# A change to a kernel

A Trainium2 kernel in raw Bass. Each change is traced through the code before it is run; then its result is given, and at the end why.

## The inputs

The reference program's inputs, by name, type and shape:

~~~text
x: float32 [4, 256, 256]
ctx_2048: float32 [4, 256, 256]
mask_Bx1xS2_ff0: float32 [4, 1, 256]
mask_BxSxS2_ff0: float32 [4, 256, 256]
L0_attn_Wq: float32 [256, 3072]
L0_attn_Wkv_a: float32 [256, 128]
L0_attn_kv_norm_w: float32 [64]
L0_attn_Wkv_b: float32 [64, 4096]
L0_attn_Wo: float32 [2048, 256]
L0_ffn_W: float32 [256, 256]
L0_ffn_gate_w: float32 [8, 256]
L0_ffn_A: float32 [8, 16, 256]
L0_ffn_B: float32 [8, 256, 16]
L1_attn_Wq: float32 [256, 2048]
L1_attn_Wk: float32 [256, 128]
L1_attn_Wv: float32 [256, 128]
L1_attn_Wo: float32 [2048, 256]
L1_xattn_Wq: float32 [256, 256]
L1_xattn_bq: float32 [256]
L1_xattn_Wkv: float32 [256, 512]
L1_xattn_bkv: float32 [512]
L1_xattn_Wp: float32 [256, 256]
L1_xattn_bp: float32 [256]
L1_ffn_lut: float32 [16]
L1_ffn_gate_idx: int32 [688, 256]
L1_ffn_up_idx: int32 [688, 256]
L1_ffn_down_idx: int32 [256, 688]
L2_attn_pre_norm_w: float32 [256]
L2_attn_w_a: float32 [256, 256]
L2_attn_w_i: float32 [256, 256]
L2_attn_w_v: float32 [256, 256]
L2_attn_out_proj_w: float32 [256, 256]
L2_attn_decay_bias: float32 [256]
L2_attn_ffn_norm_w: float32 [256]
L2_attn_w_gate_up: float32 [256, 2048]
L2_attn_w_down: float32 [1024, 256]
L2_xattn_w: float32 [256]
L2_xattn_u: float32 [256]
L2_ffn_gate_w: float32 [1024, 256]
L2_ffn_gate_b: float32 [1024]
L2_ffn_val_w: float32 [1024, 256]
L2_ffn_val_b: float32 [1024]
L2_ffn_out_w: float32 [256, 1024]
L2_ffn_out_b: float32 [256]
L3_attn_w_qkv: float32 [256, 768]
L3_attn_b_qkv: float32 [768]
L3_attn_w_out: float32 [256, 256]
L3_attn_b_out: float32 [256]
L3_xattn_wq: float32 [256, 256]
L3_xattn_bq: float32 [256]
L3_xattn_wk: float32 [256, 256]
L3_xattn_bk: float32 [256]
L3_xattn_wv: float32 [256, 256]
L3_xattn_bv: float32 [256]
L3_xattn_wo: float32 [256, 256]
L3_xattn_bo: float32 [256]
L3_ffn_W1: float32 [7, 256, 256]
L3_ffn_Wg: float32 [7, 256, 256]
L3_ffn_W2: float32 [7, 256, 256]
L3_ffn_Ws1: float32 [256, 256]
L3_ffn_Wsg: float32 [256, 256]
L3_ffn_Ws2: float32 [256, 256]
L3_ffn_gate_w: float32 [256, 7]
L3_ffn_gate_b: float32 [7]
L3_ffn_biases: float32 [7]
~~~

## The kernel

This version passes the check below. Parts that the changes do not touch are left out, as marked.

~~~python
import math
import numpy as np
import concourse.bass as bass
from concourse import mybir
from concourse.alu_op_type import AluOpType as ALU
ACT = mybir.ActivationFunctionType
AX = mybir.AxisListType
F32 = mybir.dt.float32
BF16 = mybir.dt.bfloat16
F16 = mybir.dt.float16
I16 = mybir.dt.int16
U8 = mybir.dt.uint8
I32 = mybir.dt.int32
U32 = mybir.dt.uint32
P = 128
NB, S, D = 4, 256, 256
TB = S // P
NT = NB * TB
CB = TB * D
KH = D // P
H = 16
# ... lines 22 to 29 left out
HD = D // H
# ... lines 31 to 38 left out
HG, GROUPS = 4, H // 4
# ... lines 40 to 43 left out
        self.sem, self.step, self.n, self.at = nc.alloc_semaphore(name), step, 0, {}
    def up(self, *key):
        self.n += self.step
        if key:
            self.at[key] = self.n
        return self.sem, self.step
    def all(self, *key):
        self.at[key] = self.n
    def now(self):
        return self.sem, self.n
# ... lines 54 to 65 left out
        if asked and all(x is MEET for x in asked.values()):
# ... lines 67 to 77 left out
def products(t, out, pairs, start=True, stop=True):
    n = len(pairs)
    for i, (lhs_t, rhs) in enumerate(pairs):
        ins = t.matmul(out, lhs_t, rhs, start=start and i == 0, stop=stop and i == n - 1)
    return ins
def turns(t, ident, moves):
    for out, src in moves:
        ins = t.transpose(out, src, ident[0:src.shape[0], 0:src.shape[0]])
    return ins
class Cut:
    def __init__(self, region, at=0):
        self.region, self.at = region, at
    def take(self, cols, dt=F32):
        words = cols if dt in (F32, I32, U32) else -(-cols // 2)
        r = self.region[:, self.at:self.at + words]
        self.at += words
        assert self.at <= self.region.shape[1], (self.at, self.region.shape)
        return r if dt == F32 else r.bitcast(dt)
# ... lines 96 to 99 left out
def build(nc, d, out):
    t, v, a, g, sp = nc.tensor, nc.vector, nc.scalar, nc.gpsimd, nc.sync
# ... lines 102 to 105 left out
    pair = [nc.alloc_psum_tensor(f"banks{i}{i + 1}", [P, 1024], F32) for i in (0, 2, 4)]
    rest_ = [nc.alloc_psum_tensor(f"bank{i}", [P, 512], F32) for i in range(6, 8)]
    banks = [Bank(x[:, c * 512:(c + 1) * 512]) for x in pair for c in range(2)] + [Bank(x) for x in rest_]
    wide = [x[:, :] for x in pair]
# ... lines 110 to 126 left out
    big_b = sb("big_b", 4096)
# ... lines 128 to 138 left out
    def views(n):
        ar = Cut(arena_a if n in (0, 3, 6, 9, 11) else arena_b)
        if n == 0:
            W["wkva"], W["knw"], W["rope_c"], W["rope_s"] = ar.take(KH * 128), ar.take(LORA), ar.take(TB * HR), ar.take(TB * HR)
            W["wq0"], W["wfo"], W["tri"], W["otb0"] = ar.take(KH * H * 128), ar.take(8 * D), ar.take(P, BF16), ar.take(1024)
            tmp = Cut(arena_b)
            W["wkb"], W["wqn"], W["wvb"], W["wo0"] = tmp.take(H * LORA), tmp.take(H * D), tmp.take(H * LORA), tmp.take(H * D)
# ... lines 146 to 152 left out
        if n == 3:
            W["wq3"], W["wkv3"], W["wo3"] = ar.take(KH * H * HD1), ar.take(KH * 2 * HD1), ar.take(H * D)
# ... lines 155 to 167 left out
        if n == 8:
# ... lines 169 to 172 left out
            tn = Cut(arena_a, 9300)
# ... lines 174 to 198 left out
        up = loaded[n].up if n in loaded else None
# ... lines 200 to 260 left out
        up = loaded[11].up
# ... lines 262 to 273 left out
    ts, vs, as_, gs = signal("tensor_steps"), signal("vector_steps"), signal("scalar_steps"), signal("gpsimd_steps")
# ... lines 275 to 351 left out
        for _ in range(n):
            yield MEET
    term, summed = signal("lut_terms"), signal("lut_sums")
    lut_cut = Cut(arena_b, 7168)
# ... lines 356 to 385 left out
        for _ in range(n):
# ... lines 387 to 403 left out
    class Attention:
        def __init__(self, s, dt, dv, scale, causal, outs=None, q_cols=0, depth=2, turned_in=None, turns_of=None):
            w, st = Cut(work), Cut(small)
# ... lines 407 to 511 left out
    def heads_product_tensor(A, m, blocks, weight):
# ... lines 513 to 516 left out
        for i in range(TB):
            ins = products(t, y.f[:, i * D:(i + 1) * D], [(o[:, i * P:(i + 1) * P], weight(m // 4, j)) for j, o in enumerate(blocks)])
# ... lines 519 to 528 left out
    l0x_nf, l0x_parts = big_b[:, 2048:4096], tiny[:, 36:40]
# ... lines 530 to 532 left out
    def l0_attention():
        s = "l0a"
        c = Cut(big_b)
        khat, kt_ = c.take(NB * TB * P), c.take(NB * S)
        c2 = Cut(big_a)
# ... lines 538 to 560 left out
        def tensor():
            def key_values(b):
                t.wait_ge(*(yield loaded[0], "all"))
                t.wait_ge(*(yield xt_of(s, b)))
                for i in range(TB):
                    ins = products(t, kv[b][:, i, :], [(lhs(xt, b * TB + i, k), W["wkva"][:, k * 128:(k + 1) * 128]) for k in range(KH)])
                ins.then_inc(*ts.up(s, "kv", b))
            def fold_queries(gg):
# ... lines 569 to 571 left out
                for i in range(HG):
                    h, hh = gg * HG + i, i % 2
                    ins = products(t, wq_bank[gg].f[hh * 64:(hh + 1) * 64, (i // 2) * D:(i // 2 + 1) * D],
# ... lines 575 to 580 left out
            def fold_output(gg):
                t.wait_ge(*(yield fold_o_in[gg], "all"))
                t.wait_ge(*(yield as_, s, "wq", gg))
                for i in range(HG):
                    h, hh = gg * HG + i, i % 2
                    ins = products(t, wo_bank[gg].f[hh * 64:(hh + 1) * 64, (i // 2) * D:(i // 2 + 1) * D],
                                   [(W["wvb"][:, h * LORA:(h + 1) * LORA], W["wo0"][:, h * D:(h + 1) * D])])
                ins.then_inc(*ts.up(s, "wo", gg))
            def turn_keys(b):
                t.wait_ge(*(yield gs, s, "khat", b))
                t.wait_ge(*(yield vs, s, "khat", b))
                turns(t, id_f, [(kv_bank(b)[:, 256 + i * P:256 + (i + 1) * P], khat[:, b * 256 + i * P:b * 256 + (i + 1) * P])
                                for i in range(TB)]).then_inc(*ts.up(s, "kt", b))
# ... lines 594 to 621 left out
            for n in range(UNITS + 8):
                if 0 <= n - 6 < UNITS:
                    yield from heads_tensor(A, n - 6, head_moves(n - 6))
                if n < UNITS and n % 2 == 0:
                    gg, b, _, m = unit(n)
                    for i in range(TB):
# ... lines 628 to 630 left out
                        products(t, bank.f, [(lhs(xt, b * TB + i, k), W["wq0"][:, gg * 1024 + k * 512:gg * 1024 + (k + 1) * 512])
# ... lines 632 to 645 left out
                if 0 <= n - 3 < UNITS:
# ... lines 647 to 649 left out
                    for hh in range(2):
                        if free := score_bank_free(A, u, hh, exped):
                            t.wait_ge(*(yield free))
                        for i in range(TB):
                            o = score_bank(u, hh)[:, A.ko[i]:A.ko[i] + A.kw[i]]
                            products(t, o, [(A.qt[u % 2][:, (hh * TB + i) * P:(hh * TB + i + 1) * P], kt_[:, b * S:b * S + A.kw[i]])], stop=False)
# ... lines 656 to 661 left out
        def vector():
            def context_piece(n):
# ... lines 664 to 666 left out
                to_fp8(W["ctx8"][:, c_], W["ctx"][:, c_], ctx_scale, big_b[:, 2048:2560], big_b[:, 2560:3072])
# ... lines 668 to 751 left out
        def scalar():
# ... lines 753 to 775 left out
            for b in range(NB):
                a.wait_ge(*(yield ts, s, "kt", b))
                a.copy(kt_[:, b * S:(b + 1) * S], kv_bank(b)[:, 256:512]).then_inc(*as_.up(s, "kt", b))
# ... lines 779 to 856 left out
    def cross_values_tensor(s, zs):
        t.wait_ge(*(yield loaded[4], "all"))
        for z in zs:
            k, c = z // 2, z % 2
            products(t, banks[4 + z].f, [(W["wkv4"][:, kk * 512 + D + k * P:kk * 512 + D + (k + 1) * P],
# ... lines 862 to 870 left out
    def cross_keys_tensor(s, b):
        t.wait_ge(*(yield loaded[4], "all"))
        for i in range(TB):
            ins = products(t, key_bank[b].f[:, i * D:(i + 1) * D], with_row(ctx_t, b, i, lambda k: W["wkv4"][:, k * 512:k * 512 + D], W["bk4"]))
# ... lines 875 to 878 left out
    def l0_cross():
# ... lines 880 to 887 left out
        def tensor():
# ... lines 889 to 896 left out
            for b in range(NB):
# ... lines 898 to 903 left out
                for i in range(TB):
                    ins = products(t, banks[4 + b].f[:, i * D:(i + 1) * D],
                                   [(lhs(xqt, b * TB + i, k), cq[:, b * CB + k * D:b * CB + (k + 1) * D]) for k in range(KH)], start=False, stop=i == TB - 1)
                ins.then_inc(*ts.up(s, b))
        def vector():
# ... lines 909 to 927 left out
            def rounded(b):
                c_ = slice(b * CB, (b + 1) * CB)
                to_fp8(xq[:, c_], l0x_nf[:, c_], scale, big_a[:, c_], big_b[:, c_])
# ... lines 931 to 1030 left out
    def l0_ffn():
        s = "l0f"
        GW = E0 * R0 + E0
        w = Cut(work)
# ... lines 1035 to 1039 left out
        def tensor():
            t.wait_ge(*(yield loaded[2], "all"))
            for b in range(NB):
                yield from norm_tensor(s, nf, low, [b])
                t.wait_ge(*(yield xt_of(s, b)))
                for i in range(TB):
                    ins = products(t, hb[b][:, i, :], [(lhs(xt, b * TB + i, k), W["ag2"][:, k * GW:(k + 1) * GW]) for k in range(KH)])
# ... lines 1047 to 1050 left out
            for b in range(NB + 1):
# ... lines 1052 to 1059 left out
                if b:
# ... lines 1061 to 1066 left out
                    for i in range(TB):
                        ins = products(t, banks[6 + c % 2].f[:, i * D:(i + 1) * D],
# ... lines 1069 to 1130 left out
    key_cut = Cut(arena_a, 8704 + NB * CB)
    key_scale, key_whole = [key_cut.take(64) for _ in range(NB)], [key_cut.take(512, I16) for _ in range(2)]
    sv, rv = tiny[:, 64:66], tiny[:, 66:68]
    value_cut = Cut(W["oc4"])
# ... lines 1135 to 1139 left out
    def whole_keys_vector():
        for b in range(NB):
            k_, s1, r1, ki = W["k4"][:, b * CB:(b + 1) * CB], key_scale[b][:, 0:32], key_scale[b][:, 32:64], key_whole[b % 2]
            v.tensor_reduce(s1, heads(k_), AX.X, ALU.max, apply_absolute_value=True).then_inc(*vs.up())
# ... lines 1144 to 1150 left out
            v.tensor_tensor(heads(ki), heads(k_), each(r1), ALU.mult).then_inc(*vs.up())
            yield None
            v.wait_ge(*vs.now())
            v.tensor_scalar(k_, ki, 127.0, -127.0, ALU.min, ALU.max).then_inc(*vs.up())
            yield None
            v.wait_ge(*vs.now())
            v.tensor_tensor(heads(k_), heads(k_), each(s1), ALU.mult).then_inc(*vs.up(L1X, "keys", b))
# ... lines 1158 to 1170 left out
    def l1_attention():
        s = "l1a"
        c = Cut(big_b)
        vt, kt = c.take(NB * TB * HD1), c.take(NB * S)
        nf, c2 = big_a[:, 0:NB * CB], Cut(big_a, NB * CB)
# ... lines 1176 to 1185 left out
        def tensor():
            t.wait_ge(*(yield loaded[3], "all"))
            for b in range(NB):
# ... lines 1189 to 1191 left out
                for i in range(TB):
                    ins = products(t, banks[2 + b].f[:, i * P:(i + 1) * P],
# ... lines 1194 to 1197 left out
                products(t, banks[6 + b % 2].f[:, 0:S],
# ... lines 1199 to 1201 left out
            for n in range(UNITS + 6):
                if 0 <= n - 4 < UNITS:
                    yield from heads_tensor(A, n - 4, head_moves(n - 4))
                if n < UNITS and n % 2 == 0:
                    gg, b, _, m = unit(n)
                    for hp in range(HG // 2):
# ... lines 1208 to 1210 left out
                        for i in range(2):
                            h = 2 * hp + i
                            ins = products(t, bank.f[:, i * S:(i + 1) * S],
# ... lines 1214 to 1218 left out
                if 0 <= n - 1 < UNITS:
# ... lines 1220 to 1222 left out
                    for hh in range(2):
                        if free := score_bank_free(A, u, hh, exped):
                            t.wait_ge(*(yield free))
                        for i in range(TB):
                            ins = products(t, score_bank(u, hh)[:, i * S:(i + 1) * S],
                                           [(qb[b % 2][:, (2 * p + hh) * S + i * P:(2 * p + hh) * S + (i + 1) * P], kt[:, b * S:(b + 1) * S])])
# ... lines 1229 to 1240 left out
            for b in range(NB):
                if b == 1:
                    yield from norm_vector(s, nf, None, [3])
                v.wait_ge(*(yield ts, s, "v", b))
                v.tensor_copy(vt[:, b * 256:(b + 1) * 256], banks[2 + b].f[:, 0:256]).then_inc(*vs.up())
            yield MEET
            back, keys = lut_vector(chunks), whole_keys_vector()
            for n in range(UNITS + 6):
                if 0 <= n - 2 < UNITS:
                    yield from sums_vector(A, n - 2)
                if 0 <= n - 4 < UNITS:
                    u = n - 4
                    yield from heads_vector(A, u, big_a[:, u // 2 % 2 * 1024 + u % 2 * 512:u // 2 % 2 * 1024 + u % 2 * 512 + 512], banks[6].f)
                if 0 <= n - 3 < UNITS:
                    yield from probability_turns_vector(A, n - 3)
                if 0 <= n - 1 < UNITS:
                    yield from maxima_vector(A, n - 1)
                if 0 <= n - 1 < UNITS:
                    yield from some(back, 2)
                if n >= 4:
                    yield from some(keys, 1)
                if 0 <= n - 6 and n % 2 == 0:
                    yield from heads_product_vector(A, (n - 6) // 2)
            yield MEET
        def scalar():
            yield from norm_scalar(s, nf, None, [3])
            for b in range(NB):
                a.wait_ge(*(yield ts, s, "k", b))
                a.copy(kt[:, b * S:(b + 1) * S], banks[6 + b % 2].f[:, 0:S]).then_inc(*as_.up(s, "k", b))
                if b == 0:
                    yield from turned_scalar(s, 3, by_batch)
            yield MEET
            for n in range(UNITS + 7):
                if n in (32, 34, 36):
                    yield from norm_scalar("l1x", l1x_nf, None, [(n - 32) // 2], both=True)
                if n in (34, 36, 38):
                    b = (n - 34) // 2
                    a.wait_ge(*(yield turned, "l1x", b))
                    a.copy(*copied_t(b, A.bank01["xt", b].f)).then_inc(*xt_a.up("l1x", b))
                if n < UNITS and n % 2 == 0:
                    _, b, _, m = unit(n)
                    for hp in range(HG // 2):
                        a.wait_ge(*(yield q_made, s, m, hp))
                        if m >= 2 and hp == 0:
                            a.wait_ge(*(yield scored, s, 2 * (m - 2) + 1, 1))
                        a.copy(qb[b % 2][:, hp * 512:(hp + 1) * 512], A.bank01["q", m, hp].f).then_inc(*q_lora.up(s, m, hp))
                if 0 <= n - 3 < UNITS:
                    yield from probability_turns_scalar(A, n - 3)
                if 0 <= n - 1 < UNITS:
                    yield from exponentials_scalar(A, n - 1)
                if n in (33, 35):
                    yield from whole_values_scalar((n - 33) // 2)
            yield MEET
        def gpsimd():
            yield from norm_gpsimd(s, [3])
            yield MEET
            back = lut_gpsimd(chunks)
            for n in range(UNITS + 6):
                if 0 <= n - 2 < UNITS:
                    yield from shares_gpsimd(A, n - 2)
                if 0 <= n - 1 < UNITS:
                    yield from some(back, 2)
                if n in (31, 33, 35):
                    yield from norm_gpsimd("l1x", [(n - 31) // 2])
            yield MEET
        def sync():
            yield MEET
            yield from lut_sync(chunks)
            yield MEET
        return tensor, vector, scalar, gpsimd, sync
    p_t_d = [signal(f"probabilities_t_by_dma{i}", 16) for i in range(6)]
    q_t_d = [signal(f"queries_t_by_dma{i}", 16) for i in range(2)]
    k_t_d = [signal(f"keys_t_by_dma{i}", 16) for i in range(H // 2)]
    LN255 = math.log(255.0)
    def l1_cross():
        s = "l1x"
        qx, kx = big_a.bitcast(BF16), big_b.bitcast(BF16)
        wk = Cut(work)
        vi = wk.take(NT * D, BF16)
        sq, nsq = wk.take(NT * H), wk.take(NT * H)
# ... lines 1321 to 1327 stand in the diff
        cq = Cut(arena_a, key_cut.at)
        qi = [cq.take(512, I16) for _ in range(NB)]
        kv = [W["k4"][:, b * CB:(b + 1) * CB] for b in range(NB)]
        cb = Cut(arena_a, c.at)
        eb, p8 = [cb.take(512, I16) for _ in range(6)], [cb.take(512, I16) for _ in range(6)]
        pt = [cb.take(1024, BF16) for _ in range(6)]
        vtf = W["vtf"]
        vq = vtf.bitcast(BF16)
        co = Cut(W["oc4"], value_cut.at)
        oc, ot = [co.take(D) for _ in range(2)], [co.take(D) for _ in range(2)]
        wp = [W["wp4"][:, j * D:(j + 1) * D] for j in range(KH)]
        N = H * NT
        items_tensor, items_vector, items_scalar, ffn_gpsimd, ffn_sync = l1_ffn()
        ALL_ITEMS = 2 * NB * NJ1
        def pairs(r, i):
            return r[:, i * D:(i + 1) * D].rearrange("p (r e c) -> p r e c", r=H // 2, e=2)
        def key_slots(i):
            return kx.rearrange("p (r i e s c) -> p i r e s c", r=H // 2, i=NT, e=2, s=4)[:, i]
        def query_slots(i):
            return qx.rearrange("p (i r e s c) -> p i r e s c", r=H // 2, i=NT, e=2, s=4)[:, i]
        def value_keys(c, z):
            first = c + z // 2 * 256 + z % 2
            return slice(first, first + 255, 2)
        def by_byte(r):
            return r.bitcast(U8).rearrange("p (j q e) -> p j e q", j=NT // 2, e=2)
        def at(n):
            return n // H, n % H
        def ended_at(n):
            return n // H if 0 <= n < N and n % H == H - 1 else None
        def last_bank(b):
            return 4 + b
        def batch_ended_at(n):
            i = ended_at(n)
            return i // TB if i is not None and i % TB and i // TB < NB - 1 else None
        def odd_bank(b):
            return 7
        def out_bank(i):
            return banks[6 + i % 2].f
        def tensor():
            def queries(b):
                t.wait_ge(*(yield xt_a, s, b))
                for i in range(TB):
                    ins = products(t, banks[4 + b].f[:, i * D:(i + 1) * D], with_row(xt, b, i, lambda k: W["wq4"][:, k * D:(k + 1) * D], W["bq4"]))
                ins.then_inc(*ts.up(s, "q", b))
            yield from queries(0)
            yield from norm_tensor(s, nf, last_bank, [3], by_scalar=True)
            yield from queries(1)
            yield from queries(2)
            yield from queries(3)
            for k in range(KH):
                t.wait_ge(*(yield vs, s, "values", k))
                for c in range(2):
                    z = 2 * k + c
                    turns(t, id_b, [(banks[z].h[:, i * P:(i + 1) * P], vq[:, value_keys(k * 2048 + c * 512, i)]) for i in range(4)]).then_inc(*ts.up(s, "vi", z))
            yield MEET
            for n in range(N + 14):
                if n < N:
# ... lines 1385 to 1397 stand in the diff
                    i, h = at(u)
                    t.wait_ge(*(yield gs, s, "whole", u))
                    if h == 0 and i >= 2:
                        t.wait_ge(*(yield added, s, i - 2))
                    if h == 0 and i >= 3 and i % 2:
                        t.wait_ge(*(yield xt_a, "l1f", (i - 3) // 2))
                    products(t, out_bank(i)[:, h * HD:(h + 1) * HD],
                             [(pt[u % 6][:, j * P:(j + 1) * P], vi[:, h * HD + j * D:h * HD + j * D + HD]) for j in range(NT)]).then_inc(*mixed.up(s, u))
                if (i := ended_at(n - 10)) is not None:
                    t.wait_ge(*(yield normed_o, s, i))
                    turns(t, id_f, [(out_bank(i)[:, D + j * P:D + (j + 1) * P], oc[i % 2][:, j * P:(j + 1) * P]) for j in range(KH)]).then_inc(*o_in_psum.up(s, i))
                if (i := ended_at(n - 12)) is not None:
                    t.wait_ge(*(yield o_t_a, s, i))
                    if i == 0:
                        t.wait_ge(*(yield as_, s, "weights"))
                    products(t, out_bank(i)[:, 0:D], [(ot[i % 2][:, j * P:(j + 1) * P], wp[j]) for j in range(KH)]).then_inc(*out_made.up(s, i))
                if (b := batch_ended_at(n - 19)) is not None:
                    yield from norm_tensor("l1f", big_a, odd_bank, [b], by_scalar=True)
                if n in (128, 132):
                    yield from some(items_tensor, 1)
            yield from some(items_tensor, ALL_ITEMS)
        def vector():
            def whole_queries(b):
                f = HD ** -0.5
                s1, r1 = sq[:, b * 32:(b + 1) * 32], key_scale[b][:, 32:64]
                v.wait_ge(*(yield ts, s, "q", b))
                v.tensor_reduce(s1, heads(banks[4 + b].f), AX.X, ALU.max, apply_absolute_value=True).then_inc(*vs.up())
                v.wait_ge(*vs.now())
                v.tensor_scalar(s1, s1, f / 127.0, 1e-8, ALU.mult, ALU.max).then_inc(*vs.up())
                v.wait_ge(*vs.now())
                v.reciprocal(r1, s1).then_inc(*vs.up())
                v.wait_ge(*vs.now())
                v.tensor_scalar(r1, r1, f, None, ALU.mult).then_inc(*vs.up())
                v.wait_ge(*vs.now())
                v.tensor_tensor(heads(qi[b]), heads(banks[4 + b].f), each(r1), ALU.mult).then_inc(*vs.up(s, "q", b))
            def first_rest(b):
                v.wait_ge(*(yield as_, s, "part", b, 0))
                for i in range(TB):
                    v.tensor_tensor(pairs(kr[b], i), pairs(kv[b], i), key_slots(b * TB + i)[:, :, :, 0, :], ALU.subtract).then_inc(*vs.up())
                vs.all(s, "rest", b)
            for i in range(NT):
                v.memset(key_slots(i)[:, :, :, 3, :], 0.0).then_inc(*vs.up())
            vs.all(s, "zero")
            yield from first_rest(0)
            yield from first_rest(1)
            yield from whole_queries(0)
            yield from first_rest(2)
            yield from first_rest(3)
            for k in range(KH):
                v.wait_ge(*(yield as_, s, "rounded", k))
                v.tensor_scalar(vq[:, k * 2048:k * 2048 + 1024], v16[k], 127.0, -127.0, ALU.min, ALU.max).then_inc(*vs.up(s, "values", k))
            for b in range(1, NB):
                yield from whole_queries(b)
            v.tensor_scalar(nsq, sq, -1.0, None, ALU.mult).then_inc(*vs.up())
            yield MEET
            for n in range(N + 14):
                if n < N:
                    z = n
                    v.wait_ge(*(yield scored, s, n))
                    v.tensor_reduce(mx[:, z:z + 1], wide[n % 3], AX.X, ALU.max).then_inc(*vs.up())
                    v.wait_ge(*vs.now())
                    v.tensor_scalar(mx[:, z:z + 1], mx[:, z:z + 1], nsq[:, z:z + 1], LN255, ALU.mult, ALU.add).then_inc(*neg_max.up(s, n))
                if (i := ended_at(n - 8)) is not None:
                    v.wait_ge(*(yield exped, s, n - 8))
                    v.reciprocal(rl[i % 2], ls[:, i * H:(i + 1) * H]).then_inc(*vs.up())
                    v.wait_ge(*vs.now())
                    v.wait_ge(*(yield mixed, s, n - 8))
                    if i >= 2:
                        v.wait_ge(*(yield o_in_psum, s, i - 2))
                    v.tensor_tensor(heads(oc[i % 2]), heads(out_bank(i)[:, 0:D]), each(rl[i % 2]), ALU.mult).then_inc(*normed_o.up(s, i))
                if (i := ended_at(n - 13)) is not None:
                    v.wait_ge(*(yield gs, s, "bias", i))
                    v.wait_ge(*(yield out_made, s, i))
                    x_i = x[:, i * D:(i + 1) * D]
                    v.tensor_tensor(x_i, out_bank(i)[:, 0:D], x_i, ALU.add).then_inc(*added.up(s, i))
                    v.wait_ge(*added.now())
                    v.bn_stats(stat[:, 6 * i:6 * i + 6], x_i).then_inc(*vs.up())
                    v.wait_ge(*vs.now())
                    v.bn_aggr(mv[:, 2 * i:2 * i + 2], stat[:, 6 * i:6 * i + 6]).then_inc(*vs.up())
                    if i % TB:
                        vs.all(s, "statistics", i // TB)
                if n in (131, 134):
                    yield from some(items_vector, 1)
            yield from some(items_vector, ALL_ITEMS)
        def scalar():
            def part(b, n):
                if n == 0:
                    a.wait_ge(*(yield vs, s, "keys", b))
                if n == 1:
                    a.wait_ge(*(yield vs, s, "rest", b))
                if n == 2:
                    a.wait_ge(*(yield gs, s, "rest", b))
                for i in range(TB):
                    a.copy(key_slots(b * TB + i)[:, :, :, n, :], pairs(kr[b] if n else kv[b], i)).then_inc(*as_.up())
                as_.all(s, "part", b, n)
            yield from norm_scalar(s, nf, None, [3], both=True)
            a.wait_ge(*(yield loaded[4], "all"))
            yield from part(0, 0)
            yield from part(1, 0)
            yield from turned_scalar(s, 3, last_bank)
            for b, n in ((0, 1), (2, 0), (1, 1), (3, 0), (0, 2), (2, 1), (1, 2), (3, 1), (2, 2), (3, 2)):
                yield from part(b, n)
            for z in range(2 * KH):
                k, c = z // 2, z % 2
                a.wait_ge(*(yield ts, s, "vi", z))
                a.copy(vi.rearrange("p (i f) -> p i f", i=NT)[:, c * 4:c * 4 + 4, k * P:(k + 1) * P],
                       banks[z].h[:, 0:512].rearrange("p (i f) -> p i f", i=4)).then_inc(*as_.up(s, "vi", z))
            for k in range(KH):
                a.activation(wp[k], wp[k], ACT.Identity, scale=sv[:, k:k + 1]).then_inc(*as_.up(s, "weights"))
            yield MEET
            for n in range(N + 11):
                if (b := batch_ended_at(n - 17)) is not None:
                    a.wait_ge(*(yield q_t_d[b % 2], s, b))
                    yield from norm_scalar("l1f", big_a, None, [b], both=True)
                if (b := batch_ended_at(n - 20)) is not None:
                    yield from turned_scalar("l1f", b, odd_bank)
                if n < N:
                    a.wait_ge(*(yield neg_max, s, n))
                    if n >= 6:
                        a.wait_ge(*(yield p_t_d[n % 6], s, n - 6))
                    a.activation(eb[n % 6].bitcast(U8), wide[n % 3], ACT.Exp, bias=mx[:, n:n + 1], scale=sq[:, n:n + 1],
                                 accum_out=ls[:, n:n + 1]).then_inc(*exped.up(s, n))
                if (i := ended_at(n - 10)) is not None:
                    a.wait_ge(*(yield o_in_psum, s, i))
                    if i >= 2:
                        a.wait_ge(*(yield out_made, s, i - 2))
                    a.copy(ot[i % 2], out_bank(i)[:, D:2 * D]).then_inc(*o_t_a.up(s, i))
                if n in (130, 133):
                    yield from some(items_scalar, 1)
            yield from norm_scalar("l1f", big_a, None, [3], both=True)
            yield from some(items_scalar, ALL_ITEMS)
        def gpsimd():
            yield from norm_gpsimd(s, [3])
            def second_rest(b):
                g.wait_ge(*(yield as_, s, "part", b, 1))
                for i in range(TB):
                    g.tensor_tensor(pairs(kr[b], i), pairs(kr[b], i), key_slots(b * TB + i)[:, :, :, 1, :], ALU.subtract).then_inc(*gs.up())
                gs.all(s, "rest", b)
            def spread(b):
                g.wait_ge(*(yield vs, s, "q", b))
                for i in range(TB):
                    g.tensor_scalar(query_slots(b * TB + i), pairs(qi[b], i).rearrange("p r e (o c) -> p r e o c", o=1).broadcast_to([P, H // 2, 2, 4, HD]),
                                    127.0, -127.0, ALU.min, ALU.max).then_inc(*gs.up())
                gs.all(s, "spread", b)
            yield from second_rest(0)
            yield from second_rest(1)
            yield from spread(0)
            yield from second_rest(2)
            yield from second_rest(3)
            yield MEET
            for b in range(1, NB):
                yield from spread(b)
            for n in range(N):
                g.wait_ge(*(yield p_t_d[n % 6], s, n))
                if n >= 6:
# ... lines 1553 to 1558 stand in the diff
                if (b := batch_ended_at(n - 8)) is not None:
# ... lines 1560 to 1566 stand in the diff
            sp.wait_ge(*(yield gs, s, "spread", 0))
            turn_queries(0)
            sp.wait_ge(*(yield vs, s, "zero"))
            sp.wait_ge(*(yield as_, s, "part", NB - 1, 2))
            for pr in range(3):
                turn_keys(pr)
            yield MEET
            for pr in range(3, H // 2):
                turn_keys(pr)
            for n in range(N):
                i, h = at(n)
                if h == 4 and i + 1 < NT:
# ... lines 1579 to 1584 stand in the diff
                    sp.wait_ge(*(yield gs, s, "whole", n - 6))
                sp.dma_start(p8[n % 6].rearrange("p (j q) -> p j q", j=NT // 2), eb[n % 6], transpose=True).then_inc(*p_t_d[n % 6].up(s, n))
            sp.wait_ge(*(yield added, s, NT - 1))
            yield from ffn_sync()
        return tensor, vector, scalar, gpsimd, sync
    hid_gate, hid_up = signal("gates_projected"), signal("ups_projected")
    silued, gated_ = signal("gates_silued"), signal("hidden_gated")
    h_in_psum, h_t_v, h_t_a = signal("hidden_turned"), signal("hidden_t_by_vector"), signal("hidden_t_by_scalar")
    down_made = signal("down_products")
    class Gated:
        def __init__(self, s, per, groups, gates, ups, pieces, hid, down, batch, turned, emptied, pair=None):
            self.pair = pair or (lambda q: (2 * (q % 3), [(gated_, s, q - 3)] if q >= 3 else []))
            self.s, self.per, self.groups, self.n = s, per, groups, per * groups
            self.gates, self.ups, self.pieces, self.hid, self.down = gates, ups, pieces, hid, down
            self.batch, self.turned, self.emptied = batch, turned, emptied
        def hidden(self, q):
            g, m = q // self.per, q % self.per
            return self.hid[g % len(self.hid)][:, m * 512:(m + 1) * 512]
    def of_batch(b, k):
        return xt[:, k * NB * S + b * S:k * NB * S + (b + 1) * S]
    def gated_tensor(F, between):
        for q in range(F.n + 1):
            if q < F.n:
                g = q // F.per
                b = F.batch(g)
                if q % F.per == 0:
                    t.wait_ge(*(yield F.turned(b)))
                pair, free = F.pair(q)
                for done in free:
                    t.wait_ge(*(yield done))
                for c, w_ in enumerate(F.gates(q)):
                    ins = products(t, banks[pair].f[0:w_(0).shape[1], c * S:(c + 1) * S], [(w_(k), of_batch(b, k)) for k in range(KH)])
                ins.then_inc(*hid_gate.up(F.s, q))
                for c, w_ in enumerate(F.ups(q)):
                    ins = products(t, banks[pair + 1].f[0:w_(0).shape[1], c * S:(c + 1) * S], [(w_(k), of_batch(b, k)) for k in range(KH)])
                ins.then_inc(*hid_up.up(F.s, q))
            if q and q % F.per == 0:
                g = q // F.per - 1
                t.wait_ge(*(yield gated_, F.s, q - 1))
                t.wait_ge(*(yield F.emptied(g)))
                hid = F.hid[g % len(F.hid)]
                for i in range(TB):
                    ins = products(t, banks[6 + g % 2].f[:, i * D:(i + 1) * D],
                                   [(hid[r, j * S + i * P:j * S + (i + 1) * P], w_) for j, (r, w_) in enumerate(F.down(g))])
                ins.then_inc(*down_made.up(F.s, g))
            yield from between(q)
    def gated_vector(F, evacuate, between, soon=False):
        def evacuated(q):
            if q > F.per and (q - 1) % F.per == 0:
                g = (q - 1) // F.per - 1
                v.wait_ge(*(yield down_made, F.s, g))
                yield from evacuate(g)
        for q in range(F.n + 2):
            if soon:
                yield from evacuated(q)
            if q < F.n:
                pair = F.pair(q)[0]
                o, up = F.hidden(q), banks[pair + 1].f
                v.wait_ge(*(yield silued, F.s, q))
                v.wait_ge(*(yield hid_up, F.s, q))
                for cols, _, r in F.pieces(q):
                    ins = v.tensor_tensor(o[r, cols], o[r, cols], (banks[pair].f if r.start else up)[r, cols], ALU.mult)
                ins.then_inc(*gated_.up(F.s, q))
            yield from between(q)
            if not soon:
                yield from evacuated(q)
    def gated_scalar(F, between):
        for q in range(F.n + 2):
            if q < F.n:
                g = q // F.per
                a.wait_ge(*(yield hid_gate, F.s, q))
                if g >= len(F.hid) and q % F.per == 0:
                    a.wait_ge(*(yield down_made, F.s, g - len(F.hid)))
                for cols, src, dst in F.pieces(q):
                    ins = a.activation(F.hidden(q)[dst, cols], banks[F.pair(q)[0]].f[src, cols], ACT.Silu)
                ins.then_inc(*silued.up(F.s, q))
            yield from between(q)
    def nothing(q):
        yield from ()
    TERNARY = "l2f"
# ... lines 1665 to 1724 left out
    def l1_ffn():
# ... lines 1726 to 1746 left out
        def pair(q):
            return 2 * ((q + 2) % 3), [(gated_, s, q - 3)] if q >= 3 else [(exped, "l1x", H * NT - 3 + q)]
        F = Gated(s, NJ1 // 2, NB, gates, ups, pieces, [big_b[:, i * NJ1 * S:(i + 1) * NJ1 * S] for i in range(2)], down, lambda g: g,
# ... lines 1750 to 1798 left out
    def l2_attention():
        s = "l2a"
        nf = rec_nf
        states = big_b[:, 0:NB * KH * S]
        c = Cut(arena_b)
        buf = [[c.take(512), c.take(512), c.take(512), c.take(512), big_b[:, 2048 + 512 * i:2560 + 512 * i]] for i in range(NB)]
# ... lines 1805 to 1820 left out
        def projected(j, b, bank):
            for k2 in range(KH):
                ins = products(t, bank.f[:, k2 * S:(k2 + 1) * S],
                               [(W["wa6"][:, j * 512 + k * D + k2 * P:j * 512 + k * D + (k2 + 1) * P], of_batch(b, k)) for k in range(KH)])
            ins.then_inc(*ts.up(s, "aiv", b, j))
        def tensor():
# ... lines 1827 to 1852 left out
            for b in range(NB):
# ... lines 1854 to 1859 left out
                for i in range(TB):
                    ins = products(t, banks[6 + b % 2].f[:, i * D:(i + 1) * D],
# ... lines 1862 to 2049 left out
    cut_a, cut_b, cut_c = Cut(arena_b, 4096), Cut(big_a, NB * CB), Cut(work, 2560)
    wkv_buf = [[*(cut_a.take(KH * (S + 1)) for _ in range(3)), *(cut_b.take(512) for _ in range(4))],
               [*(cut_c.take(KH * (S + 1)) for _ in range(3)), *(cut_c.take(512) for _ in range(4))]]
    wkv_rest = [[work[:, 512 * (b + 1):512 * (b + 2)], big_b[:, at:at + 512], big_b[:, at + 512:at + 1024]]
# ... lines 2054 to 2063 left out
    def wkv_maxima(b):
        on, _, _, r, _, _, _ = wkv_buf[b % 2]
        kt = seg(xt)[:, :, b * S:(b + 1) * S]
# ... lines 2067 to 2072 left out
        for k in range(KH):
            v.tensor_tensor_scan(nxt(on)[:, k], seg(wseg)[:, k], kt[:, k], BIG, ALU.add, ALU.max).then_inc(*vs.up())
        v.wait_ge(*vs.now())
        for k in range(KH):
            v.scalar_tensor_tensor(seg(r)[:, k], prev(on)[:, k], W["wu7"][:, k:k + 1], kt[:, k], ALU.add, ALU.subtract).then_inc(*vs.up())
        vs.all(WKV, "less", b)
    def wkv_first_sums(b):
        _, _, qn, _, e2, a2, _ = wkv_buf[b % 2]
# ... lines 2081 to 2086 left out
        _, pn, qn, _, _, a2, f = wkv_buf[b % 2]
# ... lines 2088 to 2114 left out
        _, _, _, _, e2, a2, f = wkv_buf[b % 2]
# ... lines 2116 to 2124 left out
        d2, _, d4 = wkv_rest[b]
# ... lines 2126 to 2135 left out
        _, _, _, r, e2, a2, f = wkv_buf[b % 2]
# ... lines 2137 to 2242 left out
    whole, whole_t = big_b[:, 2048:3072].bitcast(BF16), big_b[:, 0:1024].bitcast(BF16)
# ... lines 2244 to 2259 left out
    mask_cut = Cut(arena_b, 8448)
# ... lines 2261 to 2264 left out
    def l2_ffn():
# ... lines 2266 to 2268 left out
        c = Cut(big_a, NB * CB)
        gq, vq, oq = W["tn8"]
        hq = [c.take(HID2, BF16), big_b[:, 3072:3584].bitcast(BF16), big_b[:, 3584:4096].bitcast(BF16)]
        rnd = [c.take(HID2, I16) for _ in range(2)]
        c = Cut(work)
        tw = [c.take(512, BF16) for _ in range(4)]
        c2 = Cut(arena_a, 4096)
# ... lines 2276 to 2278 left out
        def tensor():
# ... lines 2280 to 2283 left out
            for n in range(NT + 3):
                if n < NT:
                    for z in range(2):
# ... lines 2287 to 2289 left out
                        for c_ in range(2):
# ... lines 2291 to 2293 left out
                            products(t, banks[2 * z + c_].f,
# ... lines 2295 to 2304 left out
                if 0 <= n - 3 < NT:
# ... lines 2306 to 2310 left out
                    for c_ in range(2):
                        t.wait_ge(*(yield h_t_a, s, i, c_))
                        ins = products(t, banks[6 + b % 2].f[:, i % TB * D:(i % TB + 1) * D],
# ... lines 2314 to 2425 left out
    class Narrow:
        def __init__(self, A, s_, qx, kx, tmp, qt):
            self.A, self.s_, self.qx, self.kx, self.tmp, self.qt = A, s_, qx, kx, tmp, qt
# ... lines 2429 to 2443 left out
    def parts_scalar(N, m, n):
        cur, q5 = N.current(m, n), slots(N.qx[m % 2])
# ... lines 2446 to 2452 left out
    def parts_gpsimd(N, m, n):
        cur, t3 = N.current(m, n), N.current(m, 1)
        q5, k5 = slots(N.qx[m % 2]), slots(N.kx[m % 2])
# ... lines 2456 to 2459 left out
    def narrow_turns_sync(N, m):
# ... lines 2461 to 2464 left out
        for z, x_ in enumerate((N.qx, N.kx)):
# ... lines 2466 to 2499 left out
    cross_xq = big_b[:, 2560:3584].bitcast(BF16)
    cross_tmp = [big_b[:, 3584 + i * D:3584 + (i + 1) * D] for i in range(2)]
    cross_dq, cross_iv = tiny[:, 48:56], tiny[:, 56:64]
    cross_cut = Cut(arena_a, 4096)
# ... lines 2504 to 2527 left out
    def cross_weights_tensor(A, n):
# ... lines 2529 to 2531 left out
        products(t, bank.f[:, 0:D], [(ones, cross_dg)])
# ... lines 2533 to 2539 left out
    narrow_cut = Cut(big_a, NB * CB)
    narrow_qx, narrow_kx = [narrow_cut.take(1024, BF16) for _ in range(2)], [narrow_cut.take(1024, BF16) for _ in range(2)]
    narrow_cut = Cut(big_b)
# ... lines 2543 to 2565 left out
    def cross_project_tensor(m):
# ... lines 2567 to 2574 left out
        for i in range(TB):
            products(t, bank.f[:, i * 192:i * 192 + 64],
                     [(lhs(cross_xqt, b * TB + i, k), cross_wqt[0][:, gg * 64 + k * D:gg * 64 + k * D + 64]) for k in range(KH)])
            ins = products(t, bank.f[:, i * 192 + 64:(i + 1) * 192],
# ... lines 2579 to 2607 left out
    def l3_attention():
# ... lines 2609 to 2617 left out
        def qkv_tensor(m):
# ... lines 2619 to 2624 left out
            for i in range(TB):
                ins = products(t, bank.f[:, i * 192:(i + 1) * 192],
# ... lines 2627 to 2666 left out
        def out_tensor(b):
# ... lines 2668 to 2671 left out
            for i in range(TB):
                ins = products(t, y.f[:, i * D:(i + 1) * D], [(ot[b % 2][:, gg * S + i * P:gg * S + (i + 1) * P], W["wo9"][:, gg * D:(gg + 1) * D])
# ... lines 2674 to 2812 left out
    def l3_cross():
# ... lines 2814 to 2817 left out
        c = Cut(lut_w, 1024)
# ... lines 2819 to 2893 left out
        def out_tensor(b):
# ... lines 2895 to 2897 left out
            for i in range(TB):
                ins = products(t, bank.f[:, i * D:(i + 1) * D],
# ... lines 2900 to 3036 left out
    def l3_ffn():
        s = "l3f"
        w = Cut(work)
# ... lines 3040 to 3060 left out
        F = Gated(s, 1, len(order), lambda q: weights(0, q), lambda q: weights(D, q), lambda q: BOTH, [big_b[:, i * 512:(i + 1) * 512] for i in range(4)],
                  lambda g: [(ALL, W["w11b"][:, expert(g) * 512 + k * D:expert(g) * 512 + (k + 1) * D]) for k in range(KH)],
                  lambda g: order[g][0], lambda b: (xt_a, s, b), emptied, pair)
        def tensor():
            def later(q):
# ... lines 3066 to 3069 left out
                if q == 4:
                    t.wait_ge(*(yield xt_a, s, 3))
                    for i in range(NT):
                        ins = products(t, lb[:, i, 0:NE3], [(lhs(xt, i, k), W["gw11"][:, k * NE3:(k + 1) * NE3]) for k in range(KH)])
# ... lines 3074 to 3160 left out
def layouts(i):
# ... lines 3162 to 3173 left out
    wq = i["L0_attn_Wq"].reshape(D, H, NOPE + ROPE)
    r["L0_wqn"] = wq[:, :, :NOPE].transpose(2, 1, 0).reshape(NOPE, H * D)
# ... lines 3176 to 3181 left out
    wb = i["L0_attn_Wkv_b"].reshape(LORA, H, NOPE + VDIM)
    r["L0_wkb"] = wb[:, :, :NOPE].transpose(2, 1, 0).reshape(NOPE, H * LORA)
    r["L0_wvb"] = wb[:, :, NOPE:].transpose(2, 1, 0).reshape(VDIM, H * LORA)
# ... lines 3185 to 3200 left out
    down, up = i["L1_ffn_down_idx"].T, i["L1_ffn_up_idx"].T
    down = np.concatenate([down[:-64], np.zeros((NJ1 * P - INTER, D), down.dtype), down[-64:]], 0)
# ... lines 3203 to 3243 left out
~~~

## The check

Each version is built for the chip and then run in the instruction-level simulator with its race detector on. The run must end, and the outputs must be finite and agree with the reference within bounds. A version can fail by a data race, a semaphore race, a deadlock, NaN or inf, wrong values, a read of memory that it has not written, or a refusal by the build. The simulator fills memory that was never written with NaN and refuses most reads of bytes that still belong to an earlier tile.

## Change 1, to the kernel above

~~~diff
--- before.py
+++ after.py
@@ -1321,7 +1321,9 @@
         mx, ls, rl = wk.take(NT * H), wk.take(NT * H), [wk.take(H) for _ in range(2)]
         c = Cut(arena_a)
         kt = [c.take(NT * P, BF16) for _ in range(H // 2)]
-        qt_ = [c.take(H // 2 * P, BF16) for _ in range(2)]
+        qt_ = c.take(H // 2 * P, BF16)
+        cz = Cut(big_b)
+        beside_zeros = [[cz.take(H // 2 * P, BF16) for _ in range(2)] for _ in range(2)]
         ca = Cut(arena_a, c.at)
         nf = l1x_nf
         kr = [ca.take(512) for _ in range(NB)]
@@ -1385,13 +1387,18 @@
                     i, h = at(n)
                     r = slice(64 * (h % 2), 64 * (h % 2) + 64)
                     if h == 0:
-                        t.wait_ge(*(yield q_t_d[i % 2], s, i))
+                        t.wait_ge(*(yield (gs, s, "zeros", i) if i else (q_t_d[0], s, 0)))
                     if i == 0 and h % 2 == 0:
                         t.wait_ge(*(yield k_t_d[h // 2], s))
                     if n >= 3:
                         t.wait_ge(*(yield exped, s, n - 3))
+                    if i == 0:
+                        q_, k_ = qt_[r, h // 2 * P:(h // 2 + 1) * P], kt[h // 2][r, :]
+                    else:
+                        q_, k_ = beside_zeros[i % 2][h % 2][:, h // 2 * P:(h // 2 + 1) * P], kt[h // 2]
+                        products(t, wide[n % 3][:, 0:512], [(q_, k_[:, 0:512])])
                     for c in range(2):
-                        ins = products(t, wide[n % 3][:, c * 512:(c + 1) * 512], [(qt_[i % 2][r, h // 2 * P:(h // 2 + 1) * P], kt[h // 2][r, c * 512:(c + 1) * 512])])
+                        ins = products(t, wide[n % 3][:, c * 512:(c + 1) * 512], [(q_, k_[:, c * 512:(c + 1) * 512])])
                     ins.then_inc(*scored.up(s, n))
                 if 0 <= n - 7 < N:
                     u = n - 7
@@ -1553,6 +1560,14 @@
                     g.wait_ge(*(yield mixed, s, n - 6))
                 g.tensor_scalar(pt[n % 6].rearrange("p (j e q) -> p j e q", j=NT // 2, e=2), by_byte(p8[n % 6]), 1.0, 0.0,
                                 ALU.mult, ALU.add).then_inc(*gs.up(s, "whole", n))
+                if n % H == 8 and n // H + 1 < NT:
+                    i = n // H + 1
+                    g.wait_ge(*(yield q_t_d[i % 2], s, i))
+                    for e in range(2):
+                        g.wait_ge(*gs.now())
+                        g.memset(beside_zeros[i % 2][e][64 * (1 - e):64 * (2 - e), :], 0.0).then_inc(*gs.up())
+                    gs.all(s, "zeros", i)
+                    g.wait_ge(*gs.now())
                 if n % H == 4:
                     x_i = x[:, n // H * D:(n // H + 1) * D]
                     g.tensor_tensor(x_i, x_i, W["bp4"], ALU.add).then_inc(*gs.up(s, "bias", n // H))
@@ -1560,7 +1575,8 @@
                     yield from norm_gpsimd("l1f", [b])
             yield from ffn_gpsimd()
         def turn_queries(i):
-            sp.dma_start(qt_[i % 2].rearrange("p (r q) -> p r q", r=H // 2), qx[:, i * 1024:(i + 1) * 1024], transpose=True).then_inc(*q_t_d[i % 2].up(s, i))
+            for to in beside_zeros[i % 2] if i else [qt_]:
+                sp.dma_start(to.rearrange("p (r q) -> p r q", r=H // 2), qx[:, i * 1024:(i + 1) * 1024], transpose=True).then_inc(*q_t_d[i % 2].up(s, i))
         def turn_keys(pr):
             sp.dma_start(kt[pr].rearrange("p (i c) -> p i c", i=NT), kx[:, pr * 1024:(pr + 1) * 1024], transpose=True).then_inc(*k_t_d[pr].up(s))
         def sync():
@@ -1579,6 +1595,9 @@
                     sp.wait_ge(*(yield gs, s, "spread", (i + 1) // TB))
                     if i:
                         sp.wait_ge(*(yield scored, s, i * H - 1))
+                    else:
+                        for pr in range(4):
+                            sp.wait_ge(*(yield k_t_d[pr], s))
                     turn_queries(i + 1)
                 sp.wait_ge(*(yield exped, s, n))
                 if n >= 6:
~~~

### Trace

1. Hunks in order.
 - Allocation: `qt_` becomes one buffer in `arena_a`. `beside_zeros` is four BF16 buffers cut from `big_b`. Everything cut at `c.at` moves down.
 - Tensor: the wait at h == 0 changes. For i >= 1 the operands cover 128 partitions, and one additional product goes to `wide[n % 3][:, 0:512]`.
 - GpSimd: at n % 16 == 8 there is a wait on `q_t_d`, two memsets, and a new key `"zeros", i`.
 - `turn_queries`: two transposes for i >= 1.
 - Sync: waits on `k_t_d[0..3]` before queries 1.

2. Space. `H // 2 * P` is 1024 BF16, or 512 words. `beside_zeros[0]` is big_b words 0..1023 and `beside_zeros[1]` is 1024..2047. `kt` takes 8 * 512 = 4096 words of `arena_a`, and `qt_` takes 4096..4607, so `c.at` falls from 5120 to 4608. Nothing grows in `arena_a`.

3. Do the moved buffers land on live bytes? `kr` is now 4608..6655. From `vt[:, b * 256:...]`, HD1 is 128, so `wq3`, `wkv3`, `wo3` occupy 0..4095, 4096..4607 and 4608..8703. The newly covered words 4608..5119 are the first part of `wo3`. The old `kr` at 5120 also lay in `wo3`. The first writer is Vector in `first_rest`, after its last `heads_product_vector` of l1a. That helper's body is left out, but it consumes the product whose matmuls read `wo3`, and its results come after them.

4. `eb` becomes 4608..6143, `p8` 6144..7679, `pt` 7680..10751. `eb[0]` overlaps `kr`. Its write waits `neg_max`, which follows `scored`, then `k_t_d`, then the sync wait on `"part", NB - 1, 2`. All readers of `kr` lie before that wait. `p8` and `pt` follow `exped` and `p_t_d`. The end of `pt` at 10752 no longer reaches `key_scale`, which is a smaller overlap than before.

5. Is big_b free when queries 1 arrive? `kx` fills all 4096 words, and `turn_keys(pr)` reads words pr * 512 to pr * 512 + 511. Words 0..2047 are therefore pr 0..3. Sync at n = 4, i = 0 executes `sp.wait_ge(*(yield k_t_d[pr], s))` for pr 0..3 before the new DMAs. The Trainium skill's DMA page says that two DMAs through the same engine are not ordered and that the completion semaphore gives the order; these waits supply that. `turn_keys(4..7)` reads 2048..4095, disjoint from the buffers. The direct readers of `key_slots`, `first_rest` and `second_rest`, lie before `"part", 3, 2`, as do the copies. The memset of slot 3 is covered by `"zero"`.

6. Buffer reuse. Sync i = 1, n = 20 writes queries 2 into `beside_zeros[0]`; keys 0 and 1 there were already awaited. Sync i = 2, n = 36 writes queries 3 into `beside_zeros[1]` after `scored, 31`, the last reader of queries 1. The last trip, i = 6, n = 100, writes queries 7 after `scored, 95`, the last of queries 5. Parity and wait agree. The memsets of queries i - 2 precede those matmuls through the zeros wait.

7. Semaphore totals. `turn_queries` contains no yield, so both ups happen together and the key holds the later total. `q_t_d[0]` is 16 for i = 0, then 48, 80, 112. `q_t_d[1]` is 32, 64, 96, 128. Two DMAs share one semaphore in flight. Could the wait pass on a mixture? The value awaited is the sum of both, so all 32 increments are needed. A third pair cannot be in flight: queries 3 follow `scored, 31`, which follows zeros 1, which follows `q_t_d[1]` at 32. The same argument covers queries 2 after `scored, 15`. Scalar's `q_t_d[b % 2], s, b` thus means that every read of `qx` for b (one for b = 0, two after) has ended before `norm_scalar("l1f", ...)` rewrites big_a. For batch 3, Scalar is already past `scored` of n = 127.

8. Memset halves. e = 0 clears partitions 64..127 and keeps 0..63. e = 1 clears 0..63 and keeps 64..127. The tensor code takes `beside_zeros[i % 2][h % 2]`, while the i = 0 slice `r` is 64 * (h % 2) onward. Each head keeps its own rows, and the other head's key rows meet zero. The keys are finite after transposition, so those terms are exactly zero. Every partition is written by DMA before the memset, so no unwritten NaN enters.

9. Is the memset ordered against the DMA and the matmul? GpSimd waits `q_t_d[i % 2], s, i`, then `gs.now()`, then clears each half, and `gs.all(s, "zeros", i)` names the count after both. The Tensor wait at h == 0 is on that count, so it sees the DMA half transitively. `gs.now()` also stops earlier pool steps from leaving the count ambiguous. Both memsets are SBUF writes, which GpSimd may make.

10. `yield (gs, s, "zeros", i) if i else (q_t_d[0], s, 0)` yields one tuple either way, the same form as other waits. For i = 0 the key exists from `turn_queries(0)`.

11. Deadlock. Take i = 1. GpSimd reaches zeros 1 after `whole, 8`, which needs `p_t_d` for 8, hence `exped, 8`, and `mixed, 2`. Tensor issues `mixed, 2` in trip 9, before trip 16. Queries 1 are issued by sync at n = 4 and need `spread, 0`, the keys and, from sync's earlier trips, `exped` 0..3. Sync then needs `exped` and `whole, n - 6`, all earlier. For i = 7, zeros come after n = 104 and Tensor wants them at 112. It issued `mixed, 98` in trip 105. Queries 7 at sync n = 100 need `spread, 3`, completed before the GpSimd loop, and `scored, 95`. Tensor's trip 111 wants `whole, 104`, which precedes zeros 7 on GpSimd. There is no cycle.

12. The additional product starts and stops its own group in the first bank of `wide[n % 3]`, then the c = 0 product starts again and overwrites. The value is not doubled, since `start` defaults to True. TensorE matmuls write PSUM in program order (PSUM page), and both use the same rows. Readers of the bank wait `scored`, incremented by the later c = 1 product. The bank was freed by `exped, n - 3`, awaited before all three.

13. Operand shapes: stationary [128, 128], moving [128, 512], one bank of output. `qt_[r, ...]` matches `kt[h // 2][r, :]`. The query transposes' destinations are BF16, 128 partitions, starting at multiples of 2048 bytes within `arena_a` and `big_b`, and all transposes are from SP, so a single transposing stream remains.

14. End of the phase: l1_ffn places hidden buffers in big_b from word 0. Can silu overwrite zeros buffers still being read? Tensor's first item is in trip 128, after score 127 in order. Scalar's items come at n = 130, after its own `exped, 127`, which followed `scored, 127`. Vector gates after `silued`. The left-out l1_ffn lines are not visible, but the hidden writes shown are ordered.

15. Weighing: no fault found. The riskiest access is the transposed queries 1 landing on key storage in big_b, closed by `sp.wait_ge(*(yield k_t_d[pr], s))` over pr 0..3. Next is the shared `q_t_d` pair, closed by the summed count. What remains is unseen users of big_b or of the shifted `arena_a` words. The forecast is a pass.

Verdict before the run: it passes the check (chance of passing: 87 in 100).

### Result

The version passed the check. It also gave the right result on a Trainium2 chip.

## Why change 1 passed

A near version failed with a data race:

~~~text
RaceCondition: Serialization hazard (Pool instruction with Q7 core 4 writing SBUF partitions 64-79 then Pool instruction with Q7 core 0 writing SBUF partitions 64-79): the earlier instruction is Pool instruction #575 and engine Pool is only synchronized with Pool instructions through #568 when the current instruction issues; two Q7 cores both reading, or both writing, the same 16 SBUF partitions at the same time can corrupt data and hang the Pool engine (seen on trn2 hardware). Make the Pool engine wait for the earlier instruction's completion before it issues the current one.
Earlier instruction:
[cut]
~~~

From that version to this one:

~~~diff
--- before.py
+++ after.py
@@ -1565,6 +1565,8 @@
                     g.wait_ge(*(yield q_t_d[i % 2], s, i))
                     for e in range(2):
+                        g.wait_ge(*gs.now())
                         g.memset(beside_zeros[i % 2][e][64 * (1 - e):64 * (2 - e), :], 0.0).then_inc(*gs.up())
                     gs.all(s, "zeros", i)
+                    g.wait_ge(*gs.now())
                 if n % H == 4:
                     x_i = x[:, n // H * D:(n // H + 1) * D]
~~~

The easiest place to break was the new half-height `g.memset(beside_zeros[i % 2][e][64 * (1 - e):64 * (2 - e), :], 0.0)`. In a Pool compute instruction the Q7 cores are counted from the operand's start partition. At e = 0 the operand starts at 64, so core 0 writes partitions 64-79. In a 128-partition instruction such as the `g.tensor_scalar(pt[n % 6]...)` just before, core 4 writes them.

The deciding rule comes from the message: two Q7 cores must not both write, or both read, the same 16 partitions at once, even in different buffers. The GPSIMD page adds that consecutive Pool instructions are no barrier between cores.

The near version lacked both `g.wait_ge(*gs.now())` lines. Its message names core 4 writing 64-79, then core 0. The pair is likely that `tensor_scalar` and the e = 0 memset. The wait on `q_t_d` tracks DMA, not Pool completion, and the message shows Pool synchronized only through #568 when #575 mattered.

The wait inside the loop makes Pool finish before each memset. Its e = 1 pass also covers the reverse order: the start-64 memset has ended before any later Pool instruction issues. The wait after `gs.all(s, "zeros", i)` therefore adds only the end of the e = 1 memset, which starts at partition 0 and gives each core the same partitions as a full-height instruction does; a version without that one alone was not run. The reuse of the key storage in `big_b` is separately held by the `k_t_d[pr]` waits.

The trace in hindsight. The forecast was right. Steps 5 to 7 closed the buffer and DMA risks: words 0..2047 are keys 0..3, and the totals 16, 48, 80, 112 and 32, 64, 96, 128 recount correctly. The deciding Pool risk was never raised.

Step 9 is false where it says `gs.now()` "stops earlier pool steps from leaving the count ambiguous". The wait keeps core 0 of the start-64 memset off partitions 64-79 while core 4 of an earlier instruction may still write them. The step also left the trailing wait unexplained.

Steps 3 and 14 leaned on left-out lines; within the simulator, the pass settles their doubts about unseen users of `big_b` and the shifted `arena_a` words.

To carry over. When a change adds a Pool instruction that starts at a partition other than 0, count its Q7 cores from that start and check for a Pool completion wait both before it and before the next Pool instruction with another start, even where the buffers differ.
